# Ordering of the layer-norm statistics between the Vector engine and the GpSimd engine in the cross-attention kernel

A Trainium2 kernel in raw Bass, reviewed for correctness before it was run.

## The reference

~~~python
import numpy as np
import jax
import jax.numpy as jnp
def _softmax(x, axis=-1):
    return jax.nn.softmax(x, axis=axis)
def _gelu(x):
    return jax.nn.gelu(x, approximate=True)
def _silu(x):
    return jax.nn.silu(x)
def _sigmoid(x):
    return jax.nn.sigmoid(x)
def _layernorm(x, axis=-1, eps=1e-05):
    m = jnp.mean(x, axis=axis, keepdims=True)
    v = jnp.var(x, axis=axis, keepdims=True)
    return (x - m) / jnp.sqrt(v + eps)
def _scatter_add(tgt, idx, src, axis=0):
    return tgt.at[idx].add(src)
def _segment_sum(src, seg, n):
    return jax.ops.segment_sum(src, seg, n)
kernel_name = 'mk_xattn_seq_d1_seqx_r4_1e6724'
def setup_inputs(seed: int=0):
    np.random.seed(seed)
    _w = jnp.asarray
    def _rec_inputs():
        import jax
        import jax.numpy as jnp
        _rk = jax.random.key(seed)
        x = 7.22e-05 + 1 * jax.random.normal(jax.random.fold_in(_rk, 1), (4, 1024, 256), jnp.float32)
        _lenS = 1024 - jax.random.randint(jax.random.fold_in(_rk, 7), (4,), 0, max(1, 1024 // 4) + 1, jnp.int32)
        _lenS2 = 77 - jax.random.randint(jax.random.fold_in(_rk, 8), (4,), 0, max(1, 77 // 4) + 1, jnp.int32)
        _ctx_1024P = jax.random.normal(jax.random.fold_in(_rk, 11), (4, 16, 256), jnp.float32)
        _ctx_1024c = jax.random.dirichlet(jax.random.fold_in(_rk, 511), 0.3 * jnp.ones((16,), jnp.float32), (4, 77))
        _ctx_1024t = jnp.einsum('bsk,bkd->bsd', _ctx_1024c, _ctx_1024P)
        _ctx_1024t = _ctx_1024t * jax.lax.rsqrt(jnp.mean(jnp.square(_ctx_1024t)) + 1e-12) * 0.953939
        ctx_1024 = 4.13588e-05 + 0.999923 * (_ctx_1024t + 0.3 * jax.random.normal(jax.random.fold_in(_rk, 611), (4, 77, 256), jnp.float32))
        _validS = jnp.arange(1024)[None, :] < _lenS[:, None]
        _validS2 = jnp.arange(77)[None, :] < _lenS2[:, None]
        _causal = jnp.tril(jnp.ones((1024, 1024), dtype=bool))
        mask_BxSxS2_ik1 = jnp.where(jnp.broadcast_to(_validS2[:, None, :], (4, 1024, 77)), 1, 0).astype(jnp.int32)
        return (x, ctx_1024, mask_BxSxS2_ik1)
    x, ctx_1024, mask_BxSxS2_ik1 = _rec_inputs()
    def _L0_xattn_setup():
        import jax, jax.numpy as jnp
        import numpy as np
        D_MODEL = 256
        N_HEAD = 16
        D_K = D_MODEL // N_HEAD
        LN_EPS = 1e-05
        def _split_heads(x, W):
            B, S, _ = x.shape
            y = jnp.einsum('bsd,ed->bse', x, W)
            return y.reshape(B, S, N_HEAD, D_K).transpose(0, 2, 1, 3)
        key = jax.random.key(seed)
        ks = jax.random.split(key, 9)
        B, S = (4, 512)
        scale = 1.0 / np.sqrt(D_MODEL)
        return {'query': jax.random.normal(ks[0], (B, S, D_MODEL), jnp.float32), 'key': jax.random.normal(ks[1], (B, S, D_MODEL), jnp.float32), 'value': jax.random.normal(ks[2], (B, S, D_MODEL), jnp.float32), 'mask': jax.random.randint(ks[3], (B, S, S), 0, 2, jnp.int32), 'W_Q': jax.random.normal(ks[4], (D_MODEL, D_MODEL), jnp.float32) * scale, 'W_K': jax.random.normal(ks[5], (D_MODEL, D_MODEL), jnp.float32) * scale, 'W_V': jax.random.normal(ks[6], (D_MODEL, D_MODEL), jnp.float32) * scale, 'W_O': jax.random.normal(ks[7], (D_MODEL, D_MODEL), jnp.float32) * scale, 'gamma': jnp.ones((D_MODEL,), jnp.float32), 'beta': jnp.zeros((D_MODEL,), jnp.float32)}
    _L0_xattn_all = _L0_xattn_setup()
    _L0_xattn_in = {k: v for k, v in _L0_xattn_all.items() if k in ('W_Q', 'W_K', 'W_V', 'W_O', 'gamma', 'beta')}
    del _L0_xattn_all
    return {'x': x, 'ctx_1024': ctx_1024, 'mask_BxSxS2_ik1': mask_BxSxS2_ik1, 'L0_xattn_W_Q': _L0_xattn_in['W_Q'], 'L0_xattn_W_K': _L0_xattn_in['W_K'], 'L0_xattn_W_V': _L0_xattn_in['W_V'], 'L0_xattn_W_O': _L0_xattn_in['W_O'], 'L0_xattn_gamma': _L0_xattn_in['gamma'], 'L0_xattn_beta': _L0_xattn_in['beta']}
def reference(x, ctx_1024, mask_BxSxS2_ik1, L0_xattn_W_Q, L0_xattn_W_K, L0_xattn_W_V, L0_xattn_W_O, L0_xattn_gamma, L0_xattn_beta):
    import jax
    import jax.numpy as jnp
    def _L0_xattn_ref(query, key, value, mask, W_Q, W_K, W_V, W_O, gamma, beta):
        import jax, jax.numpy as jnp
        import numpy as np
        D_MODEL = 256
        N_HEAD = 16
        D_K = D_MODEL // N_HEAD
        LN_EPS = 1e-05
        def _split_heads(x, W):
            B, S, _ = x.shape
            y = jnp.einsum('bsd,ed->bse', x, W)
            return y.reshape(B, S, N_HEAD, D_K).transpose(0, 2, 1, 3)
        residual = query
        B, S, _ = query.shape
        q = _split_heads(query, W_Q)
        k = _split_heads(key, W_K)
        v = _split_heads(value, W_V)
        scores = jnp.einsum('bhqd,bhkd->bhqk', q, k) / np.sqrt(D_K)
        scores = jnp.where(mask[:, None, :, :] == 1, jnp.float32(-1000000000.0), scores)
        p = jax.nn.softmax(scores, axis=-1)
        ctx = jnp.einsum('bhqk,bhkd->bhqd', p, v)
        concat = ctx.transpose(0, 2, 1, 3).reshape(B, S, D_MODEL)
        out = jnp.einsum('bsd,ed->bse', concat, W_O) + residual
        mu = jnp.mean(out, axis=-1, keepdims=True)
        var = jnp.mean((out - mu) ** 2, axis=-1, keepdims=True)
        return (out - mu) * jax.lax.rsqrt(var + LN_EPS) * gamma + beta
    x = _L0_xattn_ref(x, ctx_1024, ctx_1024, mask_BxSxS2_ik1, L0_xattn_W_Q, L0_xattn_W_K, L0_xattn_W_V, L0_xattn_W_O, L0_xattn_gamma, L0_xattn_beta)
    return x
_drawn_inputs = setup_inputs
def setup_inputs(seed=0):
    import zlib
    import numpy as np
    out = dict(_drawn_inputs(seed))
    spreads = {'L0_xattn_gamma': (1.0, 0.2), 'L0_xattn_beta': (0.0, 0.1)}
    factors = {}
    for name, (base, spread) in spreads.items():
        noise = np.random.default_rng([zlib.crc32(name.encode()), seed]).standard_normal(out[name].shape)
        drawn = base * np.exp(spread * noise) if base else spread * noise
        out[name] = jnp.asarray(drawn.astype(out[name].dtype))
    for name, factor in factors.items():
        out[name] = (out[name] * factor).astype(out[name].dtype)
    return out
~~~

## The kernel before

This version failed with a data race:

~~~text
RaceCondition: Single-core race (core 0)
WRITE(var_eps) without proper synchronization with prior op READ(var_eps) which is Pool instruction #84, but this WRITE is only synchronized with Pool instructions through #83.
Prior Instruction I-545 :  PL TensorTensor wait:S[y_normed]>=6 out=[dt.float32@rstd_set:[[4, 128], [1, 4]]] in=[dt.float32@var_eps_set:[[4, 128], [1, 4]], dt.float32@minus_half_set:[[4, 128], [1, 4]]] op=AluOpType.pow  update:S[rstd_ready]++1
Current Instruction I-1652 : DVE TensorScalarPtr wait:S[mv_ready]>=31 out=[dt.float32@var_eps_set:[[4, 128], [1, 3]]] in=[dt.float32@mean_var_set+1:[[8, 128], [2, 3]], 0.00001] op0=AluOpType.add reverse0=False op1=AluOpType.bypass reverse1=False apply_transpose=False is_tensor_scalar_addr=False is_scalar_tensor_tensor=False is_tensor_tensor_scan=False negate_second_output=False  update:S[ve_ready]++1
~~~

~~~python
from contextlib import ExitStack
import concourse.bass as bass
from concourse import mybir
F32 = mybir.dt.float32
F16 = mybir.dt.float16
I32 = mybir.dt.int32
ALU = mybir.AluOpType
ACT = mybir.ActivationFunctionType
AX = mybir.AxisListType
P = 128
BATCH = 4
SEQ = 1024
D = 256
HEADS = 16
DK = D // HEADS
KEYS = 77
EPS = 1e-5
BLOCK = 512
BLOCKS = BATCH * SEQ // BLOCK
TILES = BLOCK // P
HALVES = D // P
PAIRS = HEADS // 2
STEPS = PAIRS
QROWS = 3 * DK
MASK_ROW = QROWS
MAX_ROW = MASK_ROW + KEYS
KROWS = MAX_ROW + 1
BIG = 32768.0
GROUPS = [(0, 6), (6, 12), (12, 16)]
UNITS = len(GROUPS) * TILES
UNITS_AT = [2, 2, 2, 2, 2, 2, 0, 0]
UNIT_START = [sum(UNITS_AT[:s]) for s in range(STEPS)]
RLOADS = 3
GROUPS_OF = [[g for g, (lo, hi) in enumerate(GROUPS) if lo < (e + 1) * PAIRS and hi > e * PAIRS] for e in range(HALVES)]
MASK_PARTS = [(1, 5), (5, BLOCKS)]
KSCALE = 1.0 / float(DK) ** 0.5
def cross_attention(nc, x, ctx_in, mask, w_q, w_k, w_v, w_o, gamma, beta, out):
    stack = ExitStack()
    with stack:
        def sb(name, shape, dt=F32):
            return stack.enter_context(nc.sbuf_tensor(name, shape, dt))
        def ps(name, shape, dt=F32):
            return stack.enter_context(nc.psum_tensor(name, shape, dt))
        def sem(name):
            return stack.enter_context(nc.semaphore(name))
        q_scratch = [nc.dram_tensor(f"q_scratch{i}", [HEADS, 2, DK, BLOCK], F16, kind="Internal").ap() for i in range(2)]
        k_scratch = nc.dram_tensor("k_scratch", [2, HEADS, DK, BATCH * KEYS], F16, kind="Internal").ap()
        x_all = sb("x_all", [P, BLOCKS * TILES, D])
        mask_all = sb("mask_all", [P, BLOCKS * TILES, KEYS], I32)
        w_t = [sb(f"w_t{i}", [P, HALVES, D]) for i in range(4)]
        ctx_sb = sb("ctx_sb", [KEYS, BATCH, D])
        ctx_t = sb("ctx_t", [P, HALVES, BATCH * KEYS])
        k16 = sb("k16", [P, 2, HALVES, BATCH * KEYS], F16)
        kb_all = sb("kb_all", [QROWS, HEADS, BATCH * KEYS], F16)
        kb_scores = sb("kb_scores", [KROWS, HEADS, KEYS], F16)
        kb_max = sb("kb_max", [KROWS, HEADS, KEYS], F16)
        kb_tail = sb("kb_tail", [KEYS + 1, HEADS, KEYS], F16)
        v_all = sb("v_all", [P, BATCH, HEADS, 32])
        v_now = sb("v_now", [P, HEADS, 32])
        ident = sb("ident", [P, P])
        ident16 = sb("ident16", [P, P], F16)
        gamma_sb = sb("gamma_sb", [P, D])
        beta_sb = sb("beta_sb", [P, D])
        minus_half = sb("minus_half", [P, TILES])
        all_masked = sb("all_masked", [P, BLOCKS * TILES])
        not_full = sb("not_full", [P, BLOCKS * TILES])
        not_full_big = sb("not_full_big", [P, BLOCKS * TILES])
        mask16 = sb("mask16", [P, BLOCKS * TILES, KEYS], F16)
        mask_t = sb("mask_t", [KEYS, BLOCKS, BLOCK], F16)
        xs = sb("xs", [P, TILES, D])
        x_t = sb("x_t", [P, HALVES, BLOCK])
        q16 = sb("q16", [P, HALVES, 2, BLOCK], F16)
        R = [sb(f"R{i}", [KROWS, HEADS, BLOCK], F16) for i in range(2)]
        neg_max = sb("neg_max", [P, TILES, HEADS])
        neg_max_t = sb("neg_max_t", [HEADS, BLOCK], F16)
        probs = sb("probs", [P, PAIRS, 2, BLOCK])
        spare = probs[:, 4:6, :, :].rearrange("p s i q -> p (s i q)").rearrange("p (i t d) -> p i t d", t=HALVES, d=D)
        w_in = [spare[:, i, :, :] for i in range(4)]
        mask_eq = probs[:, 6:8, :, :].rearrange("p s i q -> p (s i q)").bitcast(F16)[:, 0:BLOCKS * TILES * KEYS].rearrange(
            "p (t k) -> p t k", k=KEYS)
        ctx_q = sb("ctx_q", [P, 2, BLOCK // 32, 32])
        rden = sb("rden", [P, 2, BLOCK // 32])
        ctx_n = sb("ctx_n", [P, HALVES, BLOCK // 32, 32])
        ctx_e = [sb(f"ctx_e{i}", [P, HALVES, BLOCK]) for i in range(2)]
        y = [sb(f"y{i}", [P, TILES, D]) for i in range(2)]
        bn = sb("bn", [P, TILES, 6])
        mean_var = sb("mean_var", [P, TILES, 2])
        var_eps = sb("var_eps", [P, TILES])
        neg_mean = sb("neg_mean", [P, TILES])
        rstd = sb("rstd", [P, TILES])
        shift = sb("shift", [P, TILES])
        scores_ps = [ps(f"scores_ps{i}", [P, 2, BLOCK]) for i in range(2)]
        max_ps = [ps(f"max_ps{i}", [P, BLOCK]) for i in range(2)]
        pv_ps = ps("pv_ps", [P, BLOCK])
        work_ps = ps("work_ps", [P, BLOCK])
        work16 = work_ps[:, :].bitcast(F16)
        scores16 = [t[:, :, :].rearrange("p i q -> p (i q)").bitcast(F16) for t in scores_ps]
        s_w = [sem(f"s_w{i}") for i in range(4)]
        s_ctx = sem("s_ctx")
        s_gb = sem("s_gb")
        s_x = [sem(f"s_x{i}") for i in range(BLOCKS)]
        s_mask = [sem(f"s_mask{i}") for i in range(2)]
        s_ident = sem("s_ident")
        s_zero = sem("s_zero")
        w_t_done, w_t_ready = sem("w_t_done"), sem("w_t_ready")
        c_t_done, c_t_ready = sem("c_t_done"), sem("c_t_ready")
        k_done, k_high, k_low = sem("k_done"), sem("k_high"), sem("k_low")
        v_done, v_ready, v_ones = sem("v_done"), sem("v_ready"), sem("v_ones")
        s_k_out = sem("s_k_out")
        s_kb = sem("s_kb")
        tail_ready, s_tail = sem("tail_ready"), sem("s_tail")
        kb_scores_ready, kb_max_ready, v_now_ready = sem("kb_scores_ready"), sem("kb_max_ready"), sem("v_now_ready")
        eq_ready, full_ready, not_full_ready, mask16_ready = sem("eq_ready"), sem("full_ready"), sem("not_full_ready"), sem("mask16_ready")
        xs_ready = sem("xs_ready")
        mask_t_done, mask_t_ready = sem("mask_t_done"), sem("mask_t_ready")
        x_t_done, x_t_ready = sem("x_t_done"), sem("x_t_ready")
        q_done, q_high, q_low = sem("q_done"), sem("q_high"), sem("q_low")
        s_q_out = [sem(f"s_q_out{e}") for e in range(HALVES)]
        s_R = [[sem(f"s_R{i}_{g}") for g in range(len(GROUPS))] for i in range(2)]
        max_done, max_reduced = sem("max_done"), sem("max_reduced")
        nm_done, nm_ready, s_nm = sem("nm_done"), sem("nm_ready"), sem("s_nm")
        scores_done, exp_done = sem("scores_done"), sem("exp_done")
        pv_done, pv_turned = sem("pv_done"), sem("pv_turned")
        rden_ready, ctx_normed, ctx_e_ready = sem("rden_ready"), sem("ctx_normed"), sem("ctx_e_ready")
        out_done, out_ready = sem("out_done"), sem("out_ready")
        bn_ready, mv_ready, ve_ready, rstd_ready, shift_ready = sem("bn_ready"), sem("mv_ready"), sem("ve_ready"), sem("rstd_ready"), sem("shift_ready")
        y_normed, y_gamma, y_beta = sem("y_normed"), sem("y_gamma"), sem("y_beta")
        s_store = [sem(f"s_store{i}") for i in range(2)]
        x_rows = x.rearrange("b (t p) d -> p (b t) d", p=P)
        mask_rows = mask.rearrange("b (t p) k -> p (b t) k", p=P)
        out_rows = out.rearrange("b (t p) d -> p (b t) d", p=P)
        block = stack.enter_context(nc.Block())
        def batches(eng, body):
            body(0, True, False)
            with eng.Fori(1, BATCH - 1) as b:
                body(b, False, False)
            body(BATCH - 1, False, True)
        def store_q(sp, m, par, b, e):
            sp.wait_ge(q_low, HALVES * m + e + 1)
            if not isinstance(b, int) or b > 0:
                for g in GROUPS_OF[e]:
                    sp.wait_ge(s_R[par][g], 16 * RLOADS * b)
            for part in range(2):
                sp.dma_start(q_scratch[par][e * PAIRS:(e + 1) * PAIRS, part, :, :], q16[:, e, part, :]).then_inc(s_q_out[e], 16)
        def load_mask(sp, m, par, g):
            lo, hi = GROUPS[g]
            sp.dma_start(R[par][MASK_ROW:MAX_ROW, lo:hi, :],
                         mask_t[:, bass.ds(m, 1), :].to_broadcast([KEYS, hi - lo, BLOCK])).then_inc(s_R[par][g], 16)
        def load_q(sp, par, g):
            lo, hi = GROUPS[g]
            sp.dma_start(R[par][0:2 * DK, lo:hi, :], q_scratch[par][lo:hi, :, :, :].rearrange("h l d q -> (l d) h q")
                         ).then_inc(s_R[par][g], 16)
            sp.dma_start(R[par][2 * DK:3 * DK, lo:hi, :], q_scratch[par][lo:hi, 0, :, :].rearrange("h d q -> d h q")).then_inc(s_R[par][g], 16)
        def store_out(sp, m, par):
            sp.wait_ge(y_beta, m + 1)
            sp.dma_start(out_rows[:, bass.ds(m * TILES, TILES), :], y[par][:, :, :]).then_inc(s_store[par], 16)
        @block.sync
        def _(sp):
            def load_weight(i, w):
                sp.dma_start(w_in[i][:, :, :], w.rearrange("(t p) d -> p t d", p=P)).then_inc(s_w[i], 16)
            def load_x(m):
                sp.dma_start(x_all[:, m * TILES:(m + 1) * TILES, :],
                             x_rows[:, m * TILES:(m + 1) * TILES, :]).then_inc(s_x[m], 16)
            sp.dma_start(mask_all[:, 0:TILES, :], mask_rows[:, 0:TILES, :]).then_inc(s_mask[0], 16)
            load_x(0)
            load_weight(0, w_q)
            sp.dma_start(ctx_sb[:, :, :], ctx_in.rearrange("b k d -> k b d")).then_inc(s_ctx, 16)
            load_weight(1, w_k)
            load_x(1)
            sp.dma_start(mask_all[:, TILES:, :], mask_rows[:, TILES:, :]).then_inc(s_mask[1], 16)
            load_weight(2, w_v)
            load_weight(3, w_o)
            sp.wait_ge(mask_t_ready, 1)
            for g in range(len(GROUPS)):
                load_mask(sp, 0, 0, g)
            sp.wait_ge(tail_ready, 3)
            for kb in (kb_max, kb_scores):
                sp.dma_start(kb[MASK_ROW:KROWS, :, :], kb_tail[:, :, :]).then_inc(s_tail, 16)
            for e in range(HALVES):
                store_q(sp, 0, 0, 0, e)
            sp.wait_ge(k_low, HALVES)
            sp.dma_start(k_scratch.rearrange("l (e h) d k -> (h d) (l e) k", e=HALVES), k16[:, :, :, :].rearrange("p l e k -> p (l e) k")
                         ).then_inc(s_k_out, 16)
            for g in range(len(GROUPS)):
                for e in range(HALVES):
                    if g == GROUPS_OF[e][0]:
                        sp.wait_ge(s_q_out[e], 32)
                load_q(sp, 0, g)
            sp.wait_ge(s_k_out, 16)
            for lo, hi, parts in ((0, 1, k_scratch[0]), (1, 2, k_scratch[0]), (2, 3, k_scratch[1])):
                sp.dma_start(kb_all[lo * DK:hi * DK, :, :], parts.rearrange("h d k -> d h k")).then_inc(s_kb, 16)
            for e in range(HALVES):
                store_q(sp, 1, 1, 0, e)
            sp.wait_ge(mask_t_ready, 3)
            for g in range(len(GROUPS)):
                load_mask(sp, 1, 1, g)
            for g in range(len(GROUPS)):
                for e in range(HALVES):
                    if g == GROUPS_OF[e][0]:
                        sp.wait_ge(s_q_out[e], 64)
                load_q(sp, 1, g)
            for m in range(2, BLOCKS):
                load_x(m)
            sp.dma_start(gamma_sb[:, :], gamma.rearrange("(a d) -> a d", a=1).to_broadcast([P, D])).then_inc(s_gb, 16)
            sp.dma_start(beta_sb[:, :], beta.rearrange("(a d) -> a d", a=1).to_broadcast([P, D])).then_inc(s_gb, 16)
            def body(b, first, last):
                for h in range(2):
                    n = 2 * b + h
                    if not last:
                        for e in range(HALVES):
                            store_q(sp, n + 2, h, b + 1, e)
                        for g in range(len(GROUPS)):
                            sp.wait_ge(scores_done, PAIRS * n + GROUPS[g][1] // 2)
                            for e in range(HALVES):
                                if g == GROUPS_OF[e][0]:
                                    sp.wait_ge(s_q_out[e], 32 * (n + 3))
                            load_q(sp, h, g)
                            load_mask(sp, n + 2, h, g)
                            if g == 1 and not first:
                                store_out(sp, n - 2, h)
                    else:
                        store_out(sp, n - 2, h)
            batches(sp, body)
            for h in range(2):
                store_out(sp, BLOCKS - 2 + h, h)
            for h in range(2):
                sp.wait_ge(s_store[h], 16 * BATCH)
        def pool_xs(pool, m):
            if not (isinstance(m, int) and m == 0):
                pool.wait_ge(x_t_done, HALVES * m)
            nc.gpsimd.tensor_tensor(xs[:, :, :], x_all[:, bass.ds(m * TILES, TILES), :],
                                    not_full[:, bass.ds(m * TILES, TILES)].unsqueeze(2).to_broadcast([P, TILES, D]),
                                    ALU.mult).then_inc(xs_ready, 1)
        def pool_norm(pool, m, t):
            v, u = t // 2, t % 2
            pool.wait_ge(rden_ready, 4 * m + t + 1)
            if not (isinstance(m, int) and m == 0):
                pool.wait_ge(ctx_e_ready, 2 * (m - 1) + v + 1)
            nc.gpsimd.tensor_tensor(ctx_n[:, v, :, u * DK:(u + 1) * DK], ctx_q[:, t % 2, :, 0:DK],
                                    rden[:, t % 2, :].unsqueeze(2).to_broadcast([P, BLOCK // 32, DK]),
                                    ALU.mult).then_inc(ctx_normed, 1)
        def pool_rstd(pool, m):
            pool.wait_ge(ve_ready, 3 * (m + 1))
            if not (isinstance(m, int) and m == 0):
                pool.wait_ge(y_normed, m)
            nc.gpsimd.tensor_tensor(rstd[:, :], var_eps[:, :], minus_half[:, :], ALU.pow).then_inc(rstd_ready, 1)
            pool.wait_ge(rstd_ready, m + 1)
            nc.gpsimd.tensor_tensor(shift[:, :], rstd[:, :], neg_mean[:, :], ALU.mult).then_inc(shift_ready, 1)
        def pool_gamma(pool, m, par):
            pool.wait_ge(y_normed, m + 1)
            nc.gpsimd.tensor_tensor(y[par][:, :, :], y[par][:, :, :],
                                    gamma_sb[:, :].unsqueeze(1).to_broadcast([P, TILES, D]),
                                    ALU.mult).then_inc(y_gamma, 1)
            pool.wait_ge(y_gamma, m + 1)
            nc.gpsimd.tensor_tensor(y[par][:, :, :], y[par][:, :, :],
                                    beta_sb[:, :].unsqueeze(1).to_broadcast([P, TILES, D]),
                                    ALU.add).then_inc(y_beta, 1)
        @block.gpsimd
        def _(pool):
            pool.memset(ident[:, :], 0.0).then_inc(s_ident, 1)
            pool.wait_ge(s_ident, 1)
            pool.affine_select(out=ident[:, :], in_=ident[:, :], compare_op=ALU.not_equal, fill=1.0,
                               base=0, pattern=[[-1, P]], channel_multiplier=1).then_inc(s_ident, 1)
            pool.wait_ge(s_ident, 2)
            pool.tensor_copy(ident16[:, :], ident[:, :]).then_inc(s_ident, 1)
            pool.memset(minus_half[:, :], -0.5)
            pool.wait_ge(s_x[0], 16)
            pool.wait_ge(not_full_ready, 2)
            pool_xs(pool, 0)
            pool.memset(v_all[:, :, :, :], 0.0).then_inc(s_zero, 1)
            pool.wait_ge(s_zero, 1)
            pool.memset(v_all[0:KEYS, :, :, DK:DK + 1], 1.0).then_inc(v_ones, 1)
            pool.wait_ge(s_x[1], 16)
            pool.wait_ge(not_full_ready, 4)
            pool_xs(pool, 1)
            pool.wait_ge(xs_ready, 2)
            for s in range(PAIRS):
                if s == 4:
                    pool.wait_ge(w_t_done, 4)
                if s == 6:
                    pool.wait_ge(mask16_ready, 2)
                pool.memset(probs[64:P, s, :, :], 0.0).then_inc(s_zero, 1)
            pool.wait_ge(s_zero, 1 + PAIRS)
            def body(b, first, last):
                for h in range(2):
                    n = 2 * b + h
                    if first:
                        pool.wait_ge(s_x[n + 2], 16)
                    if first and h == 1:
                        for m in range(4, BLOCKS):
                            pool.wait_ge(s_x[m], 16)
                        pool.wait_ge(s_gb, 32)
                    if not last:
                        pool_xs(pool, n + 2)
                    if not first:
                        pool_rstd(pool, n - 2)
                    if not (first and h == 0):
                        pool_norm(pool, n - 1, 2)
                        pool_norm(pool, n - 1, 3)
                    if not first:
                        pool_gamma(pool, n - 2, h)
                    pool_norm(pool, n, 0)
                    pool_norm(pool, n, 1)
            batches(pool, body)
            n = BLOCKS
            pool_norm(pool, n - 1, 2)
            pool_norm(pool, n - 1, 3)
            pool_rstd(pool, n - 2)
            pool_gamma(pool, n - 2, 0)
            pool_rstd(pool, n - 1)
            pool_gamma(pool, n - 1, 1)
        def act_x_t(act, m, t, bank):
            act.wait_ge(x_t_done, HALVES * m + t + 1)
            if not (isinstance(m, int) and m == 0):
                act.wait_ge(q_done, HALVES * m)
            nc.scalar.activation(x_t[:, t, :], bank[:, :], ACT.Copy).then_inc(x_t_ready, 1)
        def act_q_high(act, m, e, bank):
            act.wait_ge(q_done, HALVES * m + e + 1)
            if not (isinstance(m, int) and m == 0):
                act.wait_ge(s_q_out[e], 32 * m)
            nc.scalar.activation(q16[:, e, 0, :], bank[:, :], ACT.Copy).then_inc(q_high, 1)
        def act_nm(act, m, par):
            act.wait_ge(nm_done, m + 1)
            if not (isinstance(m, int) and m == 0):
                act.wait_ge(s_nm, 16 * m)
            nc.scalar.activation(neg_max_t[:, :], work_ps[0:HEADS, :], ACT.Copy).then_inc(nm_ready, 1)
            act.wait_ge(nm_ready, m + 1)
            if not (isinstance(m, int) and m < 2):
                act.wait_ge(scores_done, PAIRS * (m - 1))
            act.dma_start(R[par][MAX_ROW:KROWS, :, :], neg_max_t[:, :]).then_inc(s_nm, 16)
        def act_apply(act, m, par):
            act.wait_ge(shift_ready, m + 1)
            for t in range(TILES):
                last = nc.scalar.activation(y[par][:, t, :], y[par][:, t, :], ACT.Identity,
                                            bias=shift[:, t:t + 1], scale=rstd[:, t:t + 1])
            last.then_inc(y_normed, 1)
        @block.scalar
        def _(act):
            def copy_weight(i, count, bank):
                act.wait_ge(w_t_done, count)
                nc.scalar.activation(w_t[i][:, :, :], bank, ACT.Copy).then_inc(w_t_ready, 1)
            act.wait_ge(mask_t_done, 1)
            nc.scalar.activation(mask_t[:, 0, :], work16[0:KEYS, 0:BLOCK], ACT.Copy).then_inc(mask_t_ready, 1)
            for t in range(HALVES):
                act_x_t(act, 0, t, max_ps[t])
                if t == 0:
                    copy_weight(0, 1, scores_ps[0][:, 0, :])
            copy_weight(1, 2, scores_ps[0][:, 1, :])
            for e in range(HALVES):
                act_q_high(act, 0, e, (pv_ps, work_ps)[e])
            for e in range(HALVES):
                act.wait_ge(k_done, e + 1)
                nc.scalar.activation(k16[:, 0, e, :], max_ps[e][:, 0:BATCH * KEYS], ACT.Copy,
                                     scale=KSCALE).then_inc(k_high, 1)
            for t in range(HALVES):
                act_x_t(act, 1, t, (pv_ps, work_ps)[t])
            for i, (lo, hi) in enumerate(MASK_PARTS):
                act.wait_ge(mask_t_done, 2 + i)
                nc.scalar.activation(mask_t[:, lo:hi, :], scores16[i][0:KEYS, 0:(hi - lo) * BLOCK],
                                     ACT.Copy).then_inc(mask_t_ready, 1)
            for e in range(HALVES):
                act_q_high(act, 1, e, (pv_ps, work_ps)[e])
            for i in range(2, 4):
                copy_weight(i, i + 1, max_ps[i - 2][:, :])
            act_nm(act, 0, 0)
            for b in range(BATCH):
                act.wait_ge(v_done, b + 1)
                act.wait_ge(v_ones, 1)
                nc.scalar.activation(v_all[0:KEYS, b, :, 0:DK],
                                     scores_ps[b // 2][0:KEYS, b % 2, 0:D].rearrange("k (h d) -> k h d", d=DK),
                                     ACT.Copy).then_inc(v_ready, 1)
            def body(b, first, last):
                for h in range(2):
                    n = 2 * b + h
                    for s in range(STEPS):
                        act.wait_ge(scores_done, PAIRS * n + s + 1)
                        if not (first and h == 0):
                            act.wait_ge(pv_done, 4 * (n - 1) + 2 * (s // 4) + 2)
                        nc.scalar.activation(probs[0:KEYS, s, :, :], scores_ps[s % 2][0:KEYS, :, :],
                                             ACT.Exp).then_inc(exp_done, 1)
                        if not last:
                            if s in (0, 1):
                                act_x_t(act, n + 2, s, work_ps)
                            if s in (2, 3):
                                act_q_high(act, n + 2, s - 2, work_ps)
                        if s == 4 and not first:
                            act_apply(act, n - 2, h)
                        if s == 6 and not (last and h == 1):
                            act_nm(act, n + 1, 1 - h)
            batches(act, body)
            act_apply(act, BLOCKS - 2, 0)
            act_apply(act, BLOCKS - 1, 1)
        def dve_mask(dve, lo, hi, part):
            n, t0, t1 = part + 1, lo * TILES, hi * TILES
            dve.wait_ge(s_mask[part], 16)
            nc.vector.tensor_scalar(mask_eq[:, t0:t1, :], mask_all[:, t0:t1, :], 1.0, None, ALU.is_equal).then_inc(eq_ready, 1)
            dve.wait_ge(eq_ready, n)
            nc.vector.tensor_reduce(all_masked[:, t0:t1], mask_eq[:, t0:t1, :], AX.X, ALU.min).then_inc(full_ready, 1)
            dve.wait_ge(full_ready, n)
            nc.vector.tensor_scalar(not_full[:, t0:t1], all_masked[:, t0:t1], -1.0, 1.0, ALU.mult, ALU.add).then_inc(not_full_ready, 1)
            nc.vector.tensor_scalar(not_full_big[:, t0:t1], all_masked[:, t0:t1], -BIG, BIG, ALU.mult, ALU.add).then_inc(not_full_ready, 1)
            dve.wait_ge(not_full_ready, 2 * n)
            nc.vector.tensor_tensor(mask16[:, t0:t1, :], mask_eq[:, t0:t1, :],
                                    not_full_big[:, t0:t1].unsqueeze(2).to_broadcast([P, t1 - t0, KEYS]),
                                    ALU.mult).then_inc(mask16_ready, 1)
        def dve_q_low(dve, m, e, bank):
            dve.wait_ge(q_high, HALVES * m + e + 1)
            nc.vector.tensor_tensor(q16[:, e, 1, :], bank[:, :], q16[:, e, 0, :], ALU.subtract).then_inc(q_low, 1)
        def dve_max(dve, m, u):
            (lo, hi), t = GROUPS[u // TILES], u % TILES
            dve.wait_ge(max_done, UNITS * m + u + 1)
            if u == 0 and not (isinstance(m, int) and m == 0):
                dve.wait_ge(nm_done, m)
            nc.vector.tensor_reduce(neg_max[:, t, lo:hi],
                                    max_ps[u % 2][:, 0:(hi - lo) * KEYS].rearrange("p (h k) -> p h k", k=KEYS),
                                    AX.X, ALU.max, negate=True).then_inc(max_reduced, 1)
        def dve_turn(dve, m, t):
            dve.wait_ge(pv_done, 4 * m + t + 1)
            if not (isinstance(m, int) and m == 0 and t < 2):
                dve.wait_ge(ctx_normed, 4 * m + t - 1)
            nc.vector.transpose(ctx_q[:, t % 2, :, :], pv_ps[:, :]).then_inc(pv_turned, 1)
            dve.wait_ge(pv_turned, 4 * m + t + 1)
            nc.vector.reciprocal(rden[:, t % 2, :], ctx_q[:, t % 2, :, DK]).then_inc(rden_ready, 1)
        def dve_ctx_e(dve, m, v, par):
            dve.wait_ge(ctx_normed, 4 * m + 2 * v + 2)
            if not (isinstance(m, int) and m < 2):
                dve.wait_ge(out_done, 2 * (m - 1))
            nc.vector.transpose(ctx_e[par][:, v, :], ctx_n[:, v, :, :]).then_inc(ctx_e_ready, 1)
        def dve_residual(dve, m, par, b, half):
            dve.wait_ge(out_done, 2 * m + half + 1)
            if not isinstance(b, int) or b > 0:
                dve.wait_ge(s_store[par], 16 * b)
            nc.vector.tensor_tensor(y[par][:, 2 * half:2 * half + 2, :], work_ps[:, :].rearrange("p (t d) -> p t d", d=D),
                                    x_all[:, bass.ds(m * TILES + 2 * half, 2), :], ALU.add).then_inc(out_ready, 1)
        def dve_stats(dve, m, par):
            dve.wait_ge(out_ready, 2 * (m + 1))
            for t in range(TILES):
                if t > 0:
                    dve.wait_ge(bn_ready, TILES * m + t)
                nc.vector.bn_stats(bn[:, t, :], y[par][:, t, :]).then_inc(bn_ready, 1)
                if t > 0:
                    nc.vector.bn_aggr(mean_var[:, t - 1, :], bn[:, t - 1, :]).then_inc(mv_ready, 1)
            dve.wait_ge(bn_ready, TILES * (m + 1))
            dve.wait_ge(mv_ready, TILES * (m + 1) - 1)
            nc.vector.tensor_scalar(var_eps[:, 0:TILES - 1], mean_var[:, 0:TILES - 1, 1], EPS, None, ALU.add).then_inc(ve_ready, 1)
            nc.vector.bn_aggr(mean_var[:, TILES - 1, :], bn[:, TILES - 1, :]).then_inc(mv_ready, 1)
            dve.wait_ge(mv_ready, TILES * (m + 1))
            nc.vector.tensor_scalar(var_eps[:, TILES - 1:TILES], mean_var[:, TILES - 1:TILES, 1], EPS, None, ALU.add).then_inc(ve_ready, 1)
            if not (isinstance(m, int) and m == 0):
                dve.wait_ge(shift_ready, m)
            nc.vector.tensor_scalar(neg_mean[:, :], mean_var[:, :, 0], -1.0, None, ALU.mult).then_inc(ve_ready, 1)
        @block.vector
        def _(dve):
            dve_mask(dve, 0, 1, 0)
            nc.vector.memset(kb_tail[:, :, :], 1.0).then_inc(tail_ready, 1)
            dve.wait_ge(s_ident, 3)
            dve.wait_ge(tail_ready, 1)
            nc.vector.tensor_scalar(kb_tail[0:KEYS, 0, :], ident[0:KEYS, 0:KEYS], -BIG, None, ALU.mult).then_inc(tail_ready, 1)
            dve.wait_ge(tail_ready, 2)
            nc.vector.tensor_copy(kb_tail[0:KEYS, 1:HEADS, :],
                                  kb_tail[0:KEYS, 0, :].unsqueeze(1).to_broadcast([KEYS, HEADS - 1, KEYS])
                                  ).then_inc(tail_ready, 1)
            for t in range(HALVES):
                dve.wait_ge(c_t_done, t + 1)
                nc.vector.tensor_copy(ctx_t[:, t, :], scores_ps[1][:, t, 0:BATCH * KEYS]).then_inc(c_t_ready, 1)
            for e in range(HALVES):
                dve_q_low(dve, 0, e, (pv_ps, work_ps)[e])
            for e in range(HALVES):
                dve.wait_ge(k_high, e + 1)
                nc.vector.scalar_tensor_tensor(out=k16[:, 1, e, :], in0=max_ps[e][:, 0:BATCH * KEYS],
                                               scalar=KSCALE, in1=k16[:, 0, e, :],
                                               op0=ALU.mult, op1=ALU.subtract).then_inc(k_low, 1)
            dve_mask(dve, 1, BLOCKS, 1)
            for e in range(HALVES):
                dve_q_low(dve, 1, e, (pv_ps, work_ps)[e])
            dve.wait_ge(s_kb, 16 * 3)
            dve.wait_ge(s_tail, 32)
            nc.vector.tensor_copy(kb_max[0:QROWS, :, :], kb_all[:, :, 0:KEYS]).then_inc(kb_max_ready, 1)
            for u in range(UNITS):
                dve_max(dve, 0, u)
            def body(b, first, last):
                for h in range(2):
                    n = 2 * b + h
                    if h == 0:
                        if not first:
                            dve.wait_ge(scores_done, PAIRS * n)
                        nc.vector.tensor_copy(kb_scores[0:QROWS, :, :], kb_all[:, :, bass.ds(b * KEYS, KEYS)]
                                              ).then_inc(kb_scores_ready, 1)
                    elif not last:
                        dve.wait_ge(max_done, UNITS * (n + 1))
                        nc.vector.tensor_copy(kb_max[0:QROWS, :, :], kb_all[:, :, bass.ds((b + 1) * KEYS, KEYS)]
                                              ).then_inc(kb_max_ready, 1)
                    for s in range(STEPS):
                        if not (last and h == 1):
                            for u in range(UNITS_AT[s]):
                                dve_max(dve, n + 1, UNIT_START[s] + u)
                        if s == 0 and not first:
                            dve_stats(dve, n - 2, h)
                        if not (first and h == 0):
                            if s in (1, 2):
                                dve_turn(dve, n - 1, s + 1)
                            if s == 3:
                                dve_ctx_e(dve, n - 1, 1, 1 - h)
                            if s in (4, 7):
                                dve_residual(dve, n - 1, 1 - h, b - 1 if h == 0 else b, s // 7)
                        if s in (2, 3) and not last:
                            dve_q_low(dve, n + 2, s - 2, work_ps)
                        if s == 3 and h == 0:
                            if not first:
                                dve.wait_ge(pv_done, 4 * n)
                            else:
                                dve.wait_ge(v_ready, BATCH)
                            nc.vector.tensor_copy(v_now[:, :, :], v_all[:, bass.ds(b, 1), :, :].rearrange("p a h k -> p (a h) k")
                                                  ).then_inc(v_now_ready, 1)
                        if s in (5, 6):
                            dve_turn(dve, n, s - 5)
                        if s == 7:
                            dve_ctx_e(dve, n, 0, h)
            batches(dve, body)
            n = BLOCKS
            dve_turn(dve, n - 1, 2)
            dve_turn(dve, n - 1, 3)
            dve_stats(dve, n - 2, 0)
            dve_ctx_e(dve, n - 1, 1, 1)
            for half in range(2):
                dve_residual(dve, n - 1, 1, BATCH - 1, half)
            dve_stats(dve, n - 1, 1)
        def pe_scores(pe, m, s, par, b):
            if s == 0:
                pe.wait_ge(kb_scores_ready, b + 1)
                pe.wait_ge(s_nm, 16 * (m + 1))
            if not (isinstance(m, int) and m == 0 and s < 2):
                pe.wait_ge(exp_done, PAIRS * m + s - 1)
            for i in range(2):
                last = nc.tensor.matmul(scores_ps[s % 2][0:KEYS, i, :], kb_scores[:, 2 * s + i, :], R[par][:, 2 * s + i, :],
                                        start=True, stop=True)
            last.then_inc(scores_done, 1)
        def pe_max(pe, m, u, par, b):
            (lo, hi), t = GROUPS[u // TILES], u % TILES
            if u == 0:
                pe.wait_ge(kb_max_ready, b + 1)
            if t == 0:
                pe.wait_ge(s_R[par][u // TILES], 16 * RLOADS * (b + 1))
            if not (isinstance(m, int) and m == 0 and u < 2):
                pe.wait_ge(max_reduced, UNITS * m + u - 1)
            for i in range(hi - lo):
                last = nc.tensor.matmul(max_ps[u % 2][:, i * KEYS:(i + 1) * KEYS],
                                        R[par][0:MAX_ROW, lo + i, t * P:(t + 1) * P], kb_max[0:MAX_ROW, lo + i, :],
                                        start=True, stop=True)
            last.then_inc(max_done, 1)
        def pe_nm(pe, m):
            pe.wait_ge(max_reduced, UNITS * (m + 1))
            for t in range(TILES):
                last = nc.tensor.transpose(work_ps[0:HEADS, t * P:(t + 1) * P], neg_max[:, t, :], ident[:, :])
            last.then_inc(nm_done, 1)
        def pe_pv(pe, m, t, batches_ready):
            v, u = t // 2, t % 2
            if t == 0:
                pe.wait_ge(v_now_ready, batches_ready)
            pe.wait_ge(exp_done, PAIRS * m + 4 * (v + 1))
            if not (isinstance(m, int) and m == 0 and t == 0):
                pe.wait_ge(pv_turned, 4 * m + t)
            for j in range(4):
                last = nc.tensor.matmul(pv_ps[32 * j:32 * (j + 1), :], v_now[:, 8 * v + 2 * j + u, :],
                                        probs[:, 4 * v + j, u, :], start=True, stop=True)
            last.then_inc(pv_done, 1)
        def pe_mask_t(pe, lo, hi, bank):
            for t in range(lo * TILES, hi * TILES):
                c = (t - lo * TILES) * P
                last = nc.tensor.transpose(bank[0:KEYS, c:c + P], mask16[:, t, :], ident16[:, :])
            last.then_inc(mask_t_done, 1)
        def pe_x_t(pe, m, d, bank):
            if d == 0:
                pe.wait_ge(xs_ready, m + 1)
            for t in range(TILES):
                last = nc.tensor.transpose(bank[:, t * P:(t + 1) * P], xs[:, t, d * P:(d + 1) * P], ident[:, :])
            last.then_inc(x_t_done, 1)
        def pe_q(pe, m, e, bank):
            pe.wait_ge(x_t_ready, HALVES * (m + 1))
            for t in range(HALVES):
                last = nc.tensor.matmul(bank[:, :], w_t[0][:, t, e * P:(e + 1) * P], x_t[:, t, :],
                                        start=(t == 0), stop=(t == HALVES - 1))
            last.then_inc(q_done, 1)
        def pe_out(pe, m, par, half):
            if half == 0:
                pe.wait_ge(ctx_e_ready, HALVES * (m + 1))
            for i in range(2):
                q0 = (2 * half + i) * P
                for v in range(HALVES):
                    last = nc.tensor.matmul(work_ps[:, i * D:(i + 1) * D], ctx_e[par][:, v, q0:q0 + P], w_t[3][:, v, :],
                                            start=(v == 0), stop=(v == HALVES - 1))
            last.then_inc(out_done, 1)
        @block.tensor
        def _(pe):
            def turn_weight(i, bank):
                pe.wait_ge(s_w[i], 16)
                for t in range(HALVES):
                    for e in range(HALVES):
                        last = nc.tensor.transpose(bank[:, t * D + e * P:t * D + (e + 1) * P],
                                                   w_in[i][:, e, t * P:(t + 1) * P], ident[:, :])
                last.then_inc(w_t_done, 1)
            pe.wait_ge(s_ident, 3)
            pe.wait_ge(mask16_ready, 1)
            pe_mask_t(pe, 0, 1, work16)
            turn_weight(0, scores_ps[0][:, 0, :])
            for t in range(HALVES):
                pe_x_t(pe, 0, t, max_ps[t])
            pe.wait_ge(s_ctx, 16)
            for t in range(HALVES):
                for b in range(BATCH):
                    last = nc.tensor.transpose(scores_ps[1][:, t, b * KEYS:(b + 1) * KEYS], ctx_sb[:, b, t * P:(t + 1) * P],
                                               ident[0:KEYS, 0:KEYS])
                last.then_inc(c_t_done, 1)
            turn_weight(1, scores_ps[0][:, 1, :])
            pe.wait_ge(w_t_ready, 1)
            pe.wait_ge(mask_t_ready, 1)
            for e in range(HALVES):
                pe_q(pe, 0, e, (pv_ps, work_ps)[e])
            pe.wait_ge(c_t_ready, HALVES)
            pe.wait_ge(w_t_ready, 2)
            for e in range(HALVES):
                for t in range(HALVES):
                    last = nc.tensor.matmul(max_ps[e][:, 0:BATCH * KEYS], w_t[1][:, t, e * P:(e + 1) * P],
                                            ctx_t[:, t, :], start=(t == 0), stop=(t == HALVES - 1))
                last.then_inc(k_done, 1)
            for t in range(HALVES):
                pe.wait_ge(q_low, t + 1)
                pe_x_t(pe, 1, t, (pv_ps, work_ps)[t])
            pe.wait_ge(mask16_ready, 2)
            for i, (lo, hi) in enumerate(MASK_PARTS):
                pe_mask_t(pe, lo, hi, scores16[i])
            for e in range(HALVES):
                pe_q(pe, 1, e, (pv_ps, work_ps)[e])
            for i in range(2, 4):
                pe.wait_ge(k_low, i - 1)
                turn_weight(i, max_ps[i - 2][:, :])
            pe.wait_ge(w_t_ready, 4)
            for u in range(UNITS):
                pe_max(pe, 0, u, 0, 0)
            pe.wait_ge(q_low, 2 * HALVES)
            pe_nm(pe, 0)
            pe.wait_ge(mask_t_ready, 1 + len(MASK_PARTS))
            for b in range(BATCH):
                for t in range(HALVES):
                    last = nc.tensor.matmul(scores_ps[b // 2][0:KEYS, b % 2, 0:D], ctx_t[:, t, b * KEYS:(b + 1) * KEYS],
                                            w_t[2][:, t, :], start=(t == 0), stop=(t == HALVES - 1))
                last.then_inc(v_done, 1)
            pe.wait_ge(v_ready, BATCH)
            pe.wait_ge(s_zero, 1 + PAIRS)
            def body(b, first, last):
                for h in range(2):
                    n = 2 * b + h
                    for s in range(STEPS):
                        pe_scores(pe, n, s, h, b)
                        if not (last and h == 1):
                            for u in range(UNITS_AT[s]):
                                pe_max(pe, n + 1, UNIT_START[s] + u, 1 - h, b + h)
                        if s in (1, 2) and not (first and h == 0):
                            pe_pv(pe, n - 1, s + 1, b)
                        if s in (5, 6):
                            pe_pv(pe, n, s - 5, b + 1)
                        if not last:
                            if s == 0:
                                if first:
                                    pe.wait_ge(nm_ready, n + 1)
                                else:
                                    pe.wait_ge(out_ready, 2 * (n - 1))
                                pe_x_t(pe, n + 2, 0, work_ps)
                            if s == 1:
                                pe.wait_ge(x_t_ready, HALVES * (n + 2) + 1)
                                pe_x_t(pe, n + 2, 1, work_ps)
                            if s == 2:
                                pe_q(pe, n + 2, 0, work_ps)
                            if s == 3:
                                pe.wait_ge(q_low, HALVES * (n + 2) + 1)
                                pe_q(pe, n + 2, 1, work_ps)
                        if s == 4 and not (first and h == 0):
                            if not last:
                                pe.wait_ge(q_low, HALVES * (n + 3))
                            else:
                                pe.wait_ge(out_ready, 2 * (n - 1))
                            pe_out(pe, n - 1, 1 - h, 0)
                        if s == 6 and not (last and h == 1):
                            if first and h == 0:
                                pe.wait_ge(q_low, HALVES * (n + 3))
                            else:
                                pe.wait_ge(out_ready, 2 * (n - 1) + 1)
                            pe_nm(pe, n + 1)
                        if s == 7 and not (first and h == 0):
                            if last and h == 1:
                                pe.wait_ge(out_ready, 2 * (n - 1) + 1)
                            else:
                                pe.wait_ge(nm_ready, n + 2)
                            pe_out(pe, n - 1, 1 - h, 1)
            batches(pe, body)
            n = BLOCKS
            pe_pv(pe, n - 1, 2, BATCH)
            pe_pv(pe, n - 1, 3, BATCH)
            for half in range(2):
                pe.wait_ge(out_ready, 2 * (n - 1) + half)
                pe_out(pe, n - 1, 1, half)
_INS = ['x', 'ctx_1024', 'mask_BxSxS2_ik1', 'L0_xattn_W_Q', 'L0_xattn_W_K', 'L0_xattn_W_V', 'L0_xattn_W_O',
        'L0_xattn_gamma', 'L0_xattn_beta']
def kernel(**inputs):
    import numpy as np
    import concourse.bacc as bacc
    from concourse.bass_utils import run_bass_kernel_spmd
    nc = bacc.Bacc("TRN2", target_bir_lowering=False, num_devices=1)
    arrays, args = {}, []
    for name in _INS:
        a = np.ascontiguousarray(inputs[name])
        arrays[f"in_{name}"] = a
        args.append(nc.dram_tensor(f"in_{name}", a.shape, mybir.dt.from_np(a.dtype), kind="ExternalInput").ap())
    out = nc.dram_tensor("out", (BATCH, SEQ, D), F32, kind="ExternalOutput").ap()
    cross_attention(nc, *args, out)
    return run_bass_kernel_spmd(nc, [arrays], core_ids=[0]).results[0]["out"]
~~~

## The change

The Vector engine computes per-tile mean and variance for each 512-row block and passes `var_eps` and `neg_mean` to GpSimd. GpSimd turns them into `rstd` and `shift` for the Scalar engine to apply. Both handoff buffers are single-buffered, so block m may overwrite them only after GpSimd has consumed block m-1. The change places the wait on `shift_ready` ahead of the first write of `var_eps`, so one wait covers both buffers, while `bn_stats` and the first three `bn_aggr` still run ahead of it.

~~~diff
--- before.py
+++ after.py
@@ -439,16 +439,16 @@
                     dve.wait_ge(bn_ready, TILES * m + t)
                 nc.vector.bn_stats(bn[:, t, :], y[par][:, t, :]).then_inc(bn_ready, 1)
                 if t > 0:
                     nc.vector.bn_aggr(mean_var[:, t - 1, :], bn[:, t - 1, :]).then_inc(mv_ready, 1)
+            if not (isinstance(m, int) and m == 0):
+                dve.wait_ge(shift_ready, m)
             dve.wait_ge(bn_ready, TILES * (m + 1))
             dve.wait_ge(mv_ready, TILES * (m + 1) - 1)
             nc.vector.tensor_scalar(var_eps[:, 0:TILES - 1], mean_var[:, 0:TILES - 1, 1], EPS, None, ALU.add).then_inc(ve_ready, 1)
             nc.vector.bn_aggr(mean_var[:, TILES - 1, :], bn[:, TILES - 1, :]).then_inc(mv_ready, 1)
             dve.wait_ge(mv_ready, TILES * (m + 1))
             nc.vector.tensor_scalar(var_eps[:, TILES - 1:TILES], mean_var[:, TILES - 1:TILES, 1], EPS, None, ALU.add).then_inc(ve_ready, 1)
-            if not (isinstance(m, int) and m == 0):
-                dve.wait_ge(shift_ready, m)
             nc.vector.tensor_scalar(neg_mean[:, :], mean_var[:, :, 0], -1.0, None, ALU.mult).then_inc(ve_ready, 1)
         @block.vector
         def _(dve):
             dve_mask(dve, 0, 1, 0)
~~~

## The check

The check is the build for the chip, then a run in the instruction-level simulator with its race detector on. The run must end, and the outputs must be finite and agree with the reference within bounds. The ways it can end:

A. it passes
B. a data race: two accesses to the same memory (SBUF, PSUM or DRAM) that nothing orders, a PSUM bank conflict among them
C. a semaphore race: a wait that different increments can meet, or an increment or clear that is not ordered with a wait and can change what the wait sees
D. deadlock or hang: instructions wait on each other for ever, whether the build finds the cycle, the simulator stops, or the run times out
E. NaN or inf turns up in an output or on the way
F. wrong values: finite, but they differ from the reference by more than the check allows
G. a read of memory that was never written or still holds another tile's data, or an access out of bounds
H. the build refuses the kernel: no space, an operand or instruction that the hardware rules do not allow, or a check of the builder such as low-precision accumulation
I. the chip stops the program with an error

## The review, before the run

**`var_eps`, the reported race.** DVE writes it twice per block in `dve_stats`. GpSimd reads it once, in the `ALU.pow` of `pool_rstd`. The reported write waits for `mv_ready` at 31, so 4(m+1)-1 = 31 and m = 7, the last call.

Earlier blocks were ordered by accident: between two `dve_stats` calls DVE waits on `ctx_normed` values that GpSimd raises after its `pool_rstd`. In the tail, GpSimd runs `pool_norm(7,2)` and `pool_norm(7,3)` before `pool_rstd(6)`, so `ctx_normed` no longer covers that read.

Now `dve.wait_ge(shift_ready, m)` precedes both writes. For m = 7 it needs the seventh increment, on the `shift` multiply of `pool_rstd(6)`. That multiply is issued after `pool.wait_ge(rstd_ready, m + 1)`, so the `pow` has completed. Closed.

**`neg_mean`.** It is read by the same multiply that increments `shift_ready`. Its write is still after the wait. Closed.

**Deadlock from the earlier wait.** `pool_rstd(m-1)` needs `ve_ready` at 3m, all from blocks through m-1, and `y_normed` at m-1. Nothing needs the first two `ve_ready` increments of block m before the third, since the only wait is `3 * (m + 1)`.

The tail by numbers: `pool_rstd(6)` needs `ve_ready` 21, from the completed `dve_stats(6)`, and `y_normed` 6, from `act_apply(5)` in the last body. `dve_stats(7)` then needs `shift_ready` 7. `act_apply(6)` also needs 7. `pool_gamma(6)` needs `y_normed` 7. `pool_rstd(7)` needs `ve_ready` 24 and `y_normed` 7. There is no cycle. For m = 0 inside the loop the wait value is 0 and passes at once.

**`mean_var` and `bn`.** Only DVE touches them. Each `bn_aggr` follows a wait on the matching `bn_ready`, and the reads follow `mv_ready` 4(m+1)-1 and 4(m+1). The last `bn_aggr` writes column 3 while the first `var_eps` write reads columns 0 to 2, so they are disjoint. Reuse across blocks is unchanged, and the detector had already passed those writes for m = 7.

**`rstd`, `shift`, `y`.** `pool_rstd(m)` waits for `y_normed` m before overwriting what `act_apply(m-1)` reads. `dve_residual` waits for `s_store[par]` at 16 times the batch, and block 7 needs 48, from the stores of blocks 1, 3 and 5. The final waits are 64 each, with four stores per parity.

**Code not yet exercised.** The earlier run reached the last statistics, so the build, loops, loads, PSUM use and nearly all waits had run. What remained includes the end of the last statistics and the last `pool_rstd`, apply, gamma, beta and store, with the same pattern as earlier blocks.

**Values, never compared in the earlier run:**
- Three fp16 products qh·kh + ql·kh + qh·kl match the row order in `R` and `kb_all`. Scale 1/4 is folded into k.
- The mask adds -32768·32768 = -2^30. Both factors fit fp16, and the exp becomes zero.
- Fully masked rows get q = 0 and a zero mask, hence the uniform softmax of the reference.
- The fp16 rounding of the maximum is common to all keys of a row and cancels in normalisation.
- Head 8v+2j+u agrees across `probs`, `v_now`, `ctx_n` and `ctx_e`; the two 32×32 block transposes restore feature order. The Trainium skill's VectorE page says the DVE transposes independent 32×32 blocks, which this layout expects.
- Rows 77 to 127 of `probs` and `v_all` are zeroed, and column 16 holds ones for the denominator.
- Variance is the population one, eps precedes the power -0.5, and the residual uses unscaled `x_all`.

**PSUM.** Groups sharing a bank run one after another to completion, so the bank-wide clearing by a first matmul, described on the Trainium skill's PSUM page, loses no open partial sum.

Least trust goes to the tail after the loop, where accidental ordering disappears. The numbers above close it.

A 93%, B 3%, C 0.5%, D 1%, E 0.3%, F 1.5%, G 0.3%, H 0.3%, I 0.1%

Forecast: A.

## The result

The version passed the check.

## Why

**What the earlier run fixes.** The failing version and this one differ only in where `dve.wait_ge(shift_ready, m)` stands in `dve_stats`. The report names a DVE write of the first three columns of `var_eps` behind `wait:S[mv_ready]>=31`. From `TILES * (m + 1) - 1` = 31 it follows that m = 7. The prior read is the `pow` behind `wait:S[y_normed]>=6`, which by `pool.wait_ge(y_normed, m)` is `pool_rstd` for block 6. DVE was synchronised through Pool instruction #83, and the read was #84.

**Why `var_eps` is now ordered.** For m = 7 the wait asks for seven increments of `shift_ready`. The seventh sits on the `shift` multiply of block 6. Pool issues that multiply only after `pool.wait_ge(rstd_ready, m + 1)`, so the `pow` has completed by then. Both `var_eps` writes and the `neg_mean` write now stand after this one wait.

**Why only the tail showed it.** In the loop, `dve_stats(n - 2)` at s = 0 is followed at s = 3 by `dve_ctx_e(n - 1, 1)`, which waits for `ctx_normed` at 4(n-1)+4 = 4n. Pool raises that value in `pool_norm(n - 1, 3)`, which it runs after `pool_rstd(n - 2)`. The next statistics call is therefore ordered indirectly. In the tail, Pool runs the last two of the four `pool_norm` calls for block 7 before `pool_rstd` for block 6. The 32 that `dve_ctx_e(n - 1, 1, 1)` waits for then says nothing of the `pow`. This account comes from reading; no run above isolates it.

**Why the earlier wait does not hang.** In the DVE tail, statistics of block 6 come before statistics of block 7. The former raises `ve_ready` to 21. `pool_rstd` for block 6 needs 21 and `y_normed` 6, which the last loop body supplies through `act_apply(5)`. It then raises `shift_ready` to 7 and DVE goes on. Block 7 later brings `ve_ready` to 24 for the last `pool_rstd`. For block 0, reached through the loop register, the wait value is 0.

**Slips that would break it** (all not run):
- A wait for m + 1 would hang. DVE would wait for the block's own `shift`, which needs three `ve_ready` increments that DVE issues after the wait.
- The wait placed between the two `var_eps` writes would leave the reported write as it was.
- A wait on `rstd_ready` at m would protect `var_eps`. It would not show that the multiply had finished reading `neg_mean`.

**What the pass adds.** The final apply, gamma, beta and stores ran to the end, and the values agreed with the reference within the check's bounds. This covers the mask product of -2^30, the split fp16 scores and the 32×32 block transposes.

**Not settled.** Nothing shown measures the time cost of the earlier wait. Nor does the pass tell which other handoffs in the loop hold through direct waits and which through indirect ones.

## On a chip

No run on a chip is shown. By the Trainium skill's page "ScalarE: Activation LUTs", the engine evaluates `Exp` with piecewise cubics that are not fp32-exact, so the numeric margin there is open. The `pow` on GpSimd is likewise untested on a chip, with nothing shown either way.

## The review in hindsight

The forecast was right. The deciding step was the chain through two semaphores: the seventh `shift_ready` increment is on the multiply, and the multiply is "issued after `pool.wait_ge(rstd_ready, m + 1)`, so the `pow` has completed". Decoding `mv_ready` 31 into m = 7 placed the fault in the tail, and the counts of 21, 6, 7 and 24 then closed the hang that a wait moved earlier could have caused.

One sentence claims slightly too much. For `bn` and `mean_var` it says "the detector had already passed those writes for m = 7". The last `bn_aggr`, which writes column 3, stands after the reported write in `dve_stats`, so the report does not show that it had been checked. The conclusion still holds: only DVE touches that buffer, the last `bn_aggr` follows `dve.wait_ge(bn_ready, TILES * (m + 1))`, and the same pattern had run for earlier blocks.

## What to carry to other kernels

When a buffer is used again each trip, look for a wait that itself covers the last read, and place it before the first write of the next trip, not only before the last of several writes. Check the code after the loop separately, because another order of calls there can remove an ordering that the loop supplied indirectly. When a wait moves earlier, count whether the increments it needs depend on anything the same engine issues after it.
